# A change to a kernel

A Trainium2 kernel in raw Bass. Each change is traced through the code before it is run; then its result is given, and at the end why.

## The inputs

The reference program's inputs, by name, type and shape:

~~~text
L0_attn_u: float32 [8, 512, 128]
L0_attn_dt: float32 [64]
L0_attn_A: float32 [64]
L0_attn_Bmat: float32 [128, 64]
L0_attn_C: float32 [64, 128]
L0_attn_D: float32 [128]
L0_attn_norm_w: float32 [128]
L0_ffn_w_red: float32 [128, 16]
L0_ffn_wg: float32 [8, 16]
L0_ffn_W1: float32 [8, 128, 256]
L0_ffn_b1: float32 [8, 256]
L0_ffn_W2: float32 [8, 256, 128]
L0_ffn_b2: float32 [8, 128]
L0_c: float32 [8, 128]
L0_wmod: float32 [128, 768]
L1_attn_Wq: float32 [1024, 128]
L1_attn_Wk: float32 [1024, 128]
L1_attn_Wv: float32 [1024, 128]
L1_attn_Wlr: float32 [32, 128]
L1_attn_Wbeta: float32 [32, 128]
L1_attn_Wo: float32 [128, 1024]
L1_attn_W_in_init: float32 [1, 64, 16, 64]
L1_attn_W_out_init: float32 [1, 64, 16, 64]
L1_ffn_Wg: float32 [128, 8]
L1_ffn_W1: float32 [8, 128, 512]
L1_ffn_b1: float32 [8, 512]
L1_ffn_W2: float32 [8, 512, 128]
L1_ffn_b2: float32 [8, 128]
L1_c: float32 [8, 128]
L1_wmod: float32 [128, 768]
~~~

## The kernel

This version passes the check below. Parts that the changes do not touch are left out, as marked.

~~~python
from contextlib import ExitStack
import concourse.bass as bass
from concourse import mybir
ALU = mybir.AluOpType
ACT = mybir.ActivationFunctionType
AX_X = mybir.AxisListType.X
F32 = mybir.dt.float32
BF16 = mybir.dt.bfloat16
I32 = mybir.dt.int32
ds = bass.ds
P = 128
B, L, C = 8, 512, 128
BP = B // 2
# ... lines 14 to 19 stand in the diff
F0 = 256
F1 = 512
CAP = 256
H, D = 16, 64
HP = H // 2
HD = H * D
TILES0 = T + E
GRP = 4
ACT_TILES = 5
FRONT_NORMS = ((0, 0), (0, 1), (0, 2), (0, 3), (1, 0), (1, 1), (1, 2), (1, 3))
LN_EPS, RMS_EPS = 1e-5, 1e-6
BASE_LR, BASE_WD = 0.001, 0.9
# ... lines 32 to 40 left out
        self.outer, self.per = self.base + self.k, per
# ... lines 42 to 49 left out
def program(nc, A):
    ctx = ExitStack()
    with ctx:
# ... lines 53 to 62 left out
        w_o = sb("w_o", [P, HP * C])
        small = sb("small", [P, 512])
        masks = sb("masks", [P, 4 * P], BF16)
        before, before_own, all_ones, own_ones = (masks[:, n * P:(n + 1) * P] for n in range(4))
# ... lines 67 to 71 left out
        def view(at, n, dt=F32):
            v = arena[:, at:at + n]
            return v if dt is F32 else v.bitcast(dt)
        sums, var, rstd = small[:, 0:T], small[:, 32:32 + T], small[:, 64:64 + T]
# ... lines 76 to 79 left out
        psum = ctx.enter_context(nc.psum_tensor("psum", [P, 4096], F32))
        ps = [psum[:, 1024 * i:1024 * (i + 1)] for i in (0, 2, 1, 3)]
# ... lines 82 to 143 left out
        qk = [view(2048 * u, 2048) for u in range(2)]
# ... lines 145 to 150 left out
        zs = [view(zs_at + 2048 * u, 2048) for u in range(2)]
        wd, lr = view(19456, 1024), view(20480, 1024)
        eye = view(eye_at, D)
# ... lines 154 to 156 left out
        w_in = [view(23552 + 2048 * bp, 1024) for bp in range(BP)]
        w_out = [view(24576 + 2048 * bp, 1024) for bp in range(BP)]
        y_gated = small[:, 128:256]
        z_max = small[:, 256:288]
        z_sum, z_rec = ([small[:, 288 + 64 * k + 32 * u:320 + 64 * k + 32 * u] for u in range(2)] for k in range(2))
# ... lines 162 to 179 left out
        pe_z, pe_a, pe_vt, pe_kt, pe_pv, pe_pq, pe_pk, pe_pt, pe_ow, pe_wt, pe_gout, pe_y, pe_gin = (
            sem("pe_" + n) for n in ("z", "a", "vt", "kt", "pv", "pq", "pk", "pt", "ow", "wt", "gout", "y", "gin"))
        w_set, eye_set = sem("w_set"), sem("eye_set")
        z_maxed, z_added, pa_done, s_done, am_done = (sem(n) for n in ("z_maxed", "z_added", "pa_done", "s_done", "am_done"))
        z_centered, z_summed, pk_norm, pq_norm, silu_q, silu_k, g_done, wout_new, y_scaled, win_new = (
            sem(n) for n in ("z_centered", "z_summed", "pk_norm", "pq_norm", "silu_q", "silu_k", "g_done", "wout_new", "y_scaled", "win_new"))
        z_exp, vT_out, tanh_q, tanh_k, vtok_out, ktok_out, ptok_out, oT_out, woutT_out = (
            sem(n) for n in ("z_exp", "vT_out", "tanh_q", "tanh_k", "vtok_out", "ktok_out", "ptok_out", "oT_out", "woutT_out"))
# ... lines 188 to 205 left out
        def tiles(ap, i, n=NC):
# ... lines 207 to 209 left out
        def over_tiles(ap, n=NC):
            return ap.unsqueeze(1).to_broadcast([P, n, C])
# ... lines 212 to 214 left out
        def after(eng, sem, n):
            if n > 0:
                eng.wait_ge(sem, n)
# ... lines 218 to 227 left out
        def _(sp):
            col = lambda v: v.rearrange("(a b) -> a b", b=1)
            row = lambda v: v.rearrange("(a b) -> a b", a=1)
            def load_x(bp):
                for be in range(2):
                    sp.dma_start(x_sb[be * CH:(be + 1) * CH, bp * W8:(bp + 1) * W8].rearrange("p (t c) -> p t c", c=C),
                                 A["L0_attn_u"][2 * bp + be].rearrange("(t p) c -> p t c", p=CH)).then_inc(x_in[bp], 16)
# ... lines 235 to 237 left out
            for be in range(2):
                half = slice(be * S, be * S + S)
                sp.dma_start(dt2[half], col(A["L0_attn_dt"])).then_inc(dt_in, 16)
                sp.dma_start(a2[half], col(A["L0_attn_A"])).then_inc(dt_in, 16)
# ... lines 242 to 244 left out
            sp.dma_start(normw, col(A["L0_attn_norm_w"])).then_inc(a0_in, 16)
            for be in range(2):
                sp.dma_start(cmat[be * S:be * S + S], A["L0_attn_C"]).then_inc(a0_in, 16)
            sp.dma_start(d_bc, row(A["L0_attn_D"]).to_broadcast([P, C])).then_inc(a0_in, 16)
# ... lines 249 to 256 left out
            sp.dma_start(b1a, A["L0_ffn_b1"].rearrange("(a e) f -> a (e f)", a=1).to_broadcast([P, E * F0])).then_inc(f0_w, 16)
            sp.dma_start(b2a, A["L0_ffn_b2"].rearrange("(a e) f -> a (e f)", a=1).to_broadcast([P, E * C])).then_inc(f0_w, 16)
            for n, w in enumerate(("Wq", "Wk", "Wv")):
                sp.dma_start(w_qkv[:, n * HD:(n + 1) * HD], A[f"L1_attn_{w}T"]).then_inc(a1_w, 16)
            wo4 = A["L1_attn_WoT"].rearrange("(j e r d) c -> e r d j c", e=2, r=2, d=D)
            for q in range(2):
                for r in range(2):
                    sp.dma_start(w_o[r * D:(r + 1) * D, q * 512:(q + 1) * 512].rearrange("d (j c) -> d j c", c=C),
                                 wo4[q ^ r, r]).then_inc(a1_w, 16)
            def load_w_in(bp):
                for be in range(2):
                    half = slice(be * 512, be * 512 + 512)
                    for r in range(2):
                        sp.dma_start(w_in[bp][r * D:(r + 1) * D, half].rearrange("d (p c) -> d p c", c=D),
                                     A["W_inT"].rearrange("(p r) d c -> r d p c", r=2)[r]).then_inc(w_set, 16)
            def load_w_out(bp):
                for be in range(2):
                    half = slice(be * 512, be * 512 + 512)
                    for r in range(2):
                        for g in range(2):
                            for q in range(2):
                                sp.dma_start(w_out[bp][q * D:(q + 1) * D, half].rearrange("d (g j r c) -> d g r j c", g=2, r=2, c=D)[:, g, r],
# ... lines 279 to 306 left out
            for n in range(2 * BP):
                r0 = P + n * NC * P
                sp.dma_start(y_dram[r0:r0 + NC * P, :].rearrange("(t p) c -> p t c", p=P),
                             hT[:, T * P:(T + 1) * P].unsqueeze(1).to_broadcast([P, NC, C])).then_inc(y_zeroed, 16)
# ... lines 311 to 313 left out
            sp.dma_start(b2b, A["L1_ffn_b2"].rearrange("(a e) f -> a (e f)", a=1).to_broadcast([P, E * C])).then_inc(f1_b, 16)
# ... lines 315 to 336 left out
            for b in range(B):
                bp, be = divmod(b, 2)
                sp.wait_ge(x_final, bp + 1)
                sp.dma_start(A["out"][b].rearrange("(t p) c -> p t c", p=CH),
                             x_sb[be * CH:(be + 1) * CH, bp * W8:(bp + 1) * W8].rearrange("p (t c) -> p t c", c=C)
# ... lines 342 to 345 left out
        def _(pool):
# ... lines 347 to 358 left out
            chain.link(pool.memset(before_own[0:CH, CH:P], 0.0))
            chain.link(pool.memset(own_ones[0:CH, CH:P], 0.0))
            chain.link(pool.memset(own_ones[CH:P, 0:CH], 0.0))
# ... lines 362 to 368 left out
            chain.link(pool.memset(batch_bit[0:CH], 0.0))
            chain.link(pool.memset(batch_bit[CH:P], 1.0))
# ... lines 371 to 407 left out
            pool.tensor_copy(eye[0:D, :], ident[0:D, 0:D])
            pool.tensor_copy(eye[D:P, :], ident[D:P, D:P]).then_inc(eye_set, 1)
# ... lines 410 to 413 left out
            def decay(w, k, t, done):
                w4 = w[t % BP].rearrange("r (b p c) -> r b p c", b=2, c=D)
                d4 = wd[:, tile_of(t) * 32:tile_of(t) * 32 + 32].rearrange("r (b k p) -> r k b p", b=2, k=2)[:, k]
                pool.tensor_tensor(w4, w4, d4.unsqueeze(3).to_broadcast([P, 2, HP, D]), ALU.mult).then_inc(done, 1)
            def decay_out(t):
                pool.wait_ge(pe_ow, t + 1)
                after(pool, wout_new, t - 3)
                decay(w_out, 1, t, wout_dec)
            def decay_in(t):
                pool.wait_ge(pe_z, 2 * t + 2)
                after(pool, win_new, t - 3)
                decay(w_in, 0, t, win_dec)
            def rate(x, k, t, done):
                x3 = x.rearrange("r (h d) -> r h d", d=D)
                pool.tensor_tensor(x3, x3, lr[:, tile_of(t) * 32 + k * H:tile_of(t) * 32 + k * H + H].unsqueeze(2).to_broadcast([P, H, D]),
                                   ALU.mult).then_inc(done, 1)
            def scale_v(t):
                pool.wait_ge(vtok_out, t + 1)
                pool.wait_ge(group_rates, t // BP + 1)
                rate(v_tok[t % 2], 1, t, v_scaled)
            def scale_k(t):
                pool.wait_ge(ktok_out, t + 1)
# ... lines 436 to 441 stand in the diff
            def make_g(t):
                pool.wait_ge(am_done, t + 1)
                pool.tensor_tensor(g_tok, g_tok, p_tok, ALU.mult).then_inc(g_done, 1)
            def add_y(t):
                pool.wait_ge(y_scaled, t + 1)
                x = x_sb[:, tile_of(t) * C:(tile_of(t) + 1) * C]
                pool.tensor_tensor(x, x, y_gated, ALU.add).then_inc(x_added, 1)
            for i in range(-1, T + 1):
                if 0 <= i - 1 < T:
# ... lines 451 to 469 stand in the diff
            finish(pool, 5)
            pool.wait_ge(h_stored[0], 96)
            def fetch_rows(e):
                pool.wait_ge(x_turned, e + (TILES0 // GRP + 1))
                apart(pool)
                for t in range(2):
                    pool.indirect_dma_start(gx1[e % 2][:, t * C:(t + 1) * C], None, h_dram[1][:, :], rows_of(ids_i, e + E * t),
                                            bounds_check=B * L - 1, oob_is_err=False).then_inc(gathered[e % 2], 16)
            def scatter_rows(e, t):
                pool.indirect_dma_start(y_dram[:, :], rows_of(ids_i, e + (2 * E + E * t)), o1_st[e % 2][:, t * C:(t + 1) * C], None,
                                        bounds_check=P + 2 * B * L - 1, oob_is_err=False).then_inc(y_scattered[e % 2], 16)
# ... lines 481 to 502 left out
        def _(act):
            act.wait_ge(c_in, 32)
            act.activation(cth, ct, ACT.Tanh, scale=0.5).then_inc(cond_tanh, 1)
            act.wait_ge(dt_in, 64)
            act.activation(dt_terms[:, 0:1], dt2, ACT.Exp, scale=-1.0).then_inc(a0_exp, 1)
            act.wait_ge(a0_par, 1)
            act.activation(decay, dt_terms[:, 3:4], ACT.Exp, scale=-1.0).then_inc(a0_exp, 1)
            act.wait_ge(consts_made, 1)
            def root(k, bp):
                a, b = bp * NC, (bp + 1) * NC
                act.wait_ge(fr_var[k], bp + 1)
                act.activation(rstd[:, a:b], var[:, a:b], ACT.Sqrt, bias=ln_eps, scale=1.0 / C).then_inc(fr_std[k], 1)
            def norm(k, bp):
                act.wait_ge(fr_rates[k], bp + 1)
                after(act, fr_turned[k], bp - 1)
                for t in range(ACT_TILES):
                    n = bp * NC + t
                    last = act.activation(xn[k][bp % 2][:, t * C:(t + 1) * C], x_sb[:, n * C:(n + 1) * C], ACT.Identity,
                                          scale=rstd[:, n:n + 1], bias=sums[:, n:n + 1])
# ... lines 522 to 529 left out
            def first_hT(bp):
                act.wait_ge(cols_set, 1)
                act.wait_ge(fr_turned[0], bp + 1)
                for be in range(2):
                    b = 2 * bp + be
                    last = act.activation(hT[:, bp * W8 + be * L:bp * W8 + (be + 1) * L], ps[bp % 2][:, be * L:(be + 1) * L], ACT.Identity,
                                          scale=mod_cols[0][:, b:b + 1], bias=mod_cols[0][:, B + b:B + b + 1])
                last.then_inc(fr_hT[0], 1)
                after(act, a0_up, bp)
                for be in range(2):
                    b = 2 * bp + be
                    last = act.activation(sq[:, be * L:(be + 1) * L], ps[bp % 2][:, be * L:(be + 1) * L], ACT.Square,
                                          scale=mod_cols[0][:, b:b + 1], bias=mod_cols[0][:, B + b:B + b + 1])
                last.then_inc(a0_sq, 1)
            def rms_root(bp):
                act.wait_ge(a0_up, bp + 1)
                after(act, a0_scaled, bp - 1)
                act.activation(rms[bp % 2], ps[2][:, L:2 * L], ACT.Sqrt, bias=rms_eps, scale=1.0 / C).then_inc(a0_rms, 1)
            def spread_states(bp):
# ... lines 549 to 551 left out
                for be in range(2):
                    half = slice(be * S, be * S + S)
                    last = act.activation(xs[u][half, :].rearrange("r (t e n) -> r t e n", e=2, n=CH)[:, :, be, :],
                                          states[u][half, :].rearrange("r (t n) -> r t n", n=CH), ACT.Copy)
                last.then_inc(a0_spread, 1)
            def second_hT(bp):
                act.wait_ge(fr_turned[1], bp + 1)
                for be in range(2):
                    b = 2 * bp + be
                    last = act.activation(hT[:, bp * W8:(bp + 1) * W8].rearrange("c (t e n) -> c e t n", e=2, n=CH)[:, be],
                                          ps[0][:, be * L:(be + 1) * L].rearrange("c (t n) -> c t n", n=CH), ACT.Identity,
                                          scale=mod_cols[0][:, 2 * B + b:2 * B + b + 1], bias=mod_cols[0][:, 3 * B + b:3 * B + b + 1])
# ... lines 564 to 615 left out
            act.activation(e_exp, shifted, ACT.Exp).then_inc(ex_done, 1)
# ... lines 617 to 620 left out
            def normalise():
                act.wait_ge(fr_var[0], BP + 1)
                act.activation(rstd, var, ACT.Sqrt, bias=ln_eps, scale=1.0 / C).then_inc(fr_std[0], 1)
                act.wait_ge(fr_rates[0], BP + 1)
                with act.Fori(0, BP) as bp:
                    for t in range(ACT_TILES):
                        last = act.activation(xc[:, ds(bp * W8 + t * C, C)], x_sb[:, ds(bp * W8 + t * C, C)], ACT.Identity,
                                              scale=rstd[:, ds(bp * NC + t, 1)], bias=sums[:, ds(bp * NC + t, 1)])
# ... lines 629 to 644 left out
            def group_norm(c):
                act.wait_ge(group_rated, c + 1)
                after(act, group_turned, c)
                for bp in range(BP):
                    t = bp * NC + c
                    last = act.activation(group_x[:, bp * C:(bp + 1) * C], x_sb[:, t * C:(t + 1) * C], ACT.Identity,
                                          scale=group_rstd[:, bp:bp + 1], bias=group_bias[:, bp:bp + 1])
                last.then_inc(group_normed, 1)
            def group_hT_out(c):
                act.wait_ge(group_turned, c + 1)
                for b in range(B):
                    bp, be = divmod(b, 2)
                    at = (bp * NC + c) * P + be * CH
                    last = act.activation(hT[:, at:at + CH], ps[1][:, 512 + b * CH:512 + (b + 1) * CH], ACT.Identity,
                                          scale=mod_cols[1][:, b:b + 1], bias=mod_cols[1][:, B + b:B + b + 1])
                last.then_inc(group_hT, 1)
            def group_tanh_of(c):
                act.wait_ge(group_tok, c + 1)
                after(act, group_summed, c)
                act.activation(t_tok, ps[1 if c else 0][:, 512:768], ACT.Tanh, scale=0.5).then_inc(group_tanh, 1)
# ... lines 665 to 668 left out
            def v_tok_out(t):
                act.wait_ge(pe_vt, t + 1)
                after(act, pe_gout, t - 1)
                act.activation(by_pairs(v_tok[t % 2]), by_halves(ps[1]), ACT.Copy).then_inc(vtok_out, 1)
            def q_tanh(t):
                act.wait_ge(pe_pq, t + 1)
                after(act, silu_q, t)
                act.activation(th[0], ps[1], ACT.Tanh, scale=0.5).then_inc(tanh_q, 1)
            def k_tanh(t):
                act.wait_ge(pe_pk, t + 1)
                after(act, silu_k, t)
                act.activation(th[1], ps[3], ACT.Tanh, scale=0.5).then_inc(tanh_k, 1)
# ... lines 681 to 687 stand in the diff
                after(act, pe_gout, t)
                act.activation(by_pairs(p_tok), by_halves(ps[3]), ACT.Copy).then_inc(ptok_out, 1)
            def k_tok_out(t):
                act.wait_ge(pe_kt, t + 1)
                after(act, pe_gin, t)
                act.activation(by_pairs(k_tok), by_halves(ps[2]), ACT.Copy).then_inc(ktok_out, 1)
            def by_pairs(x):
                return x.rearrange("r (p k d) -> r k p d", k=2, d=D)
            def by_halves(x):
                return x.rearrange("r (k p d) -> r k p d", k=2, d=D)
            def w_outT_out(t):
                act.wait_ge(pe_wt, t + 1)
                after(act, pe_a, t)
                act.activation(w_outT, ps[2], ACT.Copy).then_inc(woutT_out, 1)
            def oT_of(t):
                act.wait_ge(pe_ow, t + 1)
                after(act, pe_y, t)
                act.activation(oT, ps[0], ACT.Copy).then_inc(oT_out, 1)
            group_root(0)
            group_norm(0)
# ... lines 708 to 720 stand in the diff
                if 0 <= i + 1 < T:
# ... lines 722 to 738 stand in the diff
                if i % 4 == 3 and i // 4 + 2 < NC:
                    group_norm(i // 4 + 2)
            finish(act, 4)
            normalise()
            out_of_turn()
            act.wait_ge(oh_done, 2)
            act.activation(pr1, sh1, ACT.Exp).then_inc(ex_done, 1)
            finish(act, 5)
            g0 = TILES0 // GRP
            act.wait_ge(f1_b, 48)
            with act.Fori(0, E // 2) as i:
# ... lines 750 to 757 left out
            for bp in range(BP):
                act.wait_ge(y_in[bp], 32)
                for t in range(NC):
                    at = (2 * bp + 1) * W8 + t * C
                    last = act.activation(back1[:, at:at + C], back1[:, at:at + C], ACT.Copy,
                                          scale=wk[:, T + bp * NC + t:T + bp * NC + t + 1])
# ... lines 764 to 766 left out
        def _(dve):
            chain = Chain(dve, dve_step)
            def measure(k, bp):
# ... lines 770 to 782 left out
                chain.link(dve.tensor_tensor(diff, s3[:, 1, :], s3[:, 4, :], ALU.subtract))
                chain.link(dve.tensor_tensor(diff, diff, diff, ALU.mult))
                dve.scalar_tensor_tensor(var[:, a:b], diff, C / 4.0, both, ALU.mult, ALU.add).then_inc(fr_var[k], 1)
            def rates(k, bp):
                a, b = bp * NC, (bp + 1) * NC
                dve.wait_ge(fr_std[k], bp + 1)
                chain.link(dve.reciprocal(rstd[:, a:b], rstd[:, a:b]))
                dve.scalar_tensor_tensor(sums[:, a:b], sums[:, a:b], -0.5, rstd[:, a:b], ALU.mult, ALU.mult).then_inc(fr_rates[k], 1)
            def hold_gate(l, j):
                g = mod[l][:, :].rearrange("p (b j c) -> p b j c", j=6, c=C)[:, :, j, :]
                for half in (slice(0, 2), slice(2, 4)):
                    h = g[:, half]
# ... lines 795 to 799 left out
            def scale_up(bp):
                dve.wait_ge(a0_rms, bp + 1)
                dve.reciprocal(rms[bp % 2], rms[bp % 2]).then_inc(a0_rec, 1)
# ... lines 803 to 822 left out
            for l in range(2):
                dve.tensor_scalar(st[l].rearrange("k (b n) -> k b n", n=CH),
                                  cth[:, 8 * l:8 * l + 8].unsqueeze(2).to_broadcast([P, B, CH]), 0.5, None, ALU.mult
# ... lines 826 to 828 left out
            chain.link(dve.reciprocal(dts, dt_terms[:, 1:2]))
# ... lines 830 to 839 left out
            chain.link(dve.tensor_copy(a_bc, decay.to_broadcast([P, L])))
# ... lines 841 to 850 left out
            dve.tensor_reduce(wg_t[0:E, 0:1], wg_n[0:E, :], AX_X, ALU.add).then_inc(gw, 1)
# ... lines 852 to 857 left out
            chain.link(dve.reciprocal(wg_t[0:E, 2:3], wg_t[0:E, 1:2]))
# ... lines 859 to 888 left out
            def logits_out(f, dst):
                dve.wait_ge(lg_mm, f + 1)
                at = 0 if f else L
                dve.tensor_copy(dst, ps[2][:, at:at + T * E]).then_inc(lg_out, 1)
            te = lambda ap: ap.rearrange("p (t e) -> p t e", e=E)
            over_e = lambda ap: ap.unsqueeze(2).to_broadcast([P, ap.shape[1], E])
            over_t = lambda ap, n=T: ap.unsqueeze(1).to_broadcast([P, n, ap.shape[1]])
# ... lines 896 to 898 left out
            chain.link(dve.tensor_reduce(mx, te(logits), AX_X, ALU.max))
            chain.link(dve.tensor_tensor(te(shifted), te(logits), over_e(mx), ALU.subtract))
            chain.link(dve.scalar_tensor_tensor(te(pick), te(shifted), 0.0, over_t(first_w), ALU.is_equal, ALU.mult))
            dve.tensor_reduce(m2, te(pick), AX_X, ALU.max).then_inc(oh_done, 1)
# ... lines 903 to 906 left out
            chain.link(dve.tensor_reduce(e_sum, te(e_exp), AX_X, ALU.add))
            chain.link(dve.reciprocal(score, e_sum))
# ... lines 909 to 913 left out
            chain.link(dve.tensor_tensor(rank, cum, totals, ALU.subtract))
# ... lines 915 to 917 left out
            chain.link(dve.tensor_tensor(c3, cnt.unsqueeze(2).to_broadcast([P, E, T]), over_t(edges, E), ALU.is_gt))
            chain.link(dve.tensor_reduce(n_tiles[:, 0:E], c3, AX_X, ALU.add))
            chain.link(dve.tensor_tensor_scan(t_end[:, 0:E], ones_f[:, 0:E], n_tiles[:, 0:E], 0.0, ALU.mult, ALU.add))
            chain.link(dve.tensor_tensor(t_start[:, 0:E], t_end[:, 0:E], n_tiles[:, 0:E], ALU.subtract))
# ... lines 922 to 924 left out
            chain.link(dve.tensor_reduce(slot_f, te(rank), AX_X, ALU.add))
# ... lines 926 to 930 left out
            chain.link(dve.tensor_tensor(c3, iota_t.unsqueeze(2).to_broadcast([P, 40, E]), over_t(t_end[:, 0:E], 40), ALU.is_ge))
            chain.link(dve.tensor_reduce(t_exp_f, c3, AX_X, ALU.add))
# ... lines 933 to 940 left out
            chain.link(dve.tensor_tensor(t3, over_t(iota_t), tile_f.unsqueeze(2).to_broadcast([P, T, 40]), ALU.is_equal))
            dve.tensor_tensor(r3[:, :, 0, :], t3, tile_no.unsqueeze(2).to_broadcast([P, T, 40]), ALU.mult)
            dve.tensor_scalar(r3[:, :, 1, :], t3, part_no, None, ALU.mult).then_inc(rhs_ready, 1)
            with dve.Fori(0, T // 8) as i:
                dve.tensor_tensor(r_hot[:, ds(i * (8 * P), 8 * P)].rearrange("p (t s) -> p t s", s=P), over_t(iota_b[:, 0:P], 8),
                                  row_f[:, ds(i * 8, 8)].unsqueeze(2).to_broadcast([P, 8, P]), ALU.is_equal).then_inc(hot_made, 1)
# ... lines 947 to 996 left out
            def group_take(c):
                b3 = back[c % 2].rearrange("p (b c) -> p b c", c=C)
                of_tiles = score.rearrange("p (b t) -> p b t", t=NC)[:, :, c].unsqueeze(2).to_broadcast([P, BP, C])
# ... lines 1000 to 1014 left out
            def group_rate(c):
                dve.wait_ge(group_std, c + 1)
                chain.link(dve.reciprocal(group_rstd, group_rstd))
                mv = group_mv.rearrange("p (b k) -> p b k", k=2)
                dve.scalar_tensor_tensor(group_bias, mv[:, :, 0], -1.0, group_rstd, ALU.mult, ALU.mult).then_inc(group_rated, 1)
            def group_rates_out(c):
                dve.wait_ge(group_summed, c + 1)
                sums_of = ps[1 if c else 0]
                dve.tensor_scalar(wd.rearrange("r (b t g) -> r b t g", b=BP, t=NC)[:, :, c, :],
                                  sums_of[:, 768:896].rearrange("r (b g) -> r b g", b=BP), BASE_WD * 0.5 / CH, BASE_WD * 0.5, ALU.mult, ALU.add)
                for k in range(2):
                    f = BASE_LR * (0.25, 0.5)[k]
                    last = dve.tensor_scalar(lr.rearrange("r (b t k h) -> r b t k h", b=BP, t=NC, k=2)[:, :, c, k, :],
                                             sums_of[:, 512:640].rearrange("r (b k h) -> r b k h", b=BP, k=2)[:, :, k, :],
                                             f / CH, f, ALU.mult, ALU.add)
                last.then_inc(group_rates, 1)
            h3 = lambda ap: ap.rearrange("r (h d) -> r h d", d=D)
            def q_silu(t):
                dve.wait_ge(tanh_q, t + 1)
                after(dve, pe_z, 2 * t - 2)
                dve.scalar_tensor_tensor(qk[t % 2][:, 0:1024], th[0], 1.0, ps[1], ALU.add, ALU.mult).then_inc(silu_q, 1)
            def k_silu(t):
                dve.wait_ge(tanh_k, t + 1)
                after(dve, pe_z, 2 * t - 2)
                after(dve, pe_kt, t - 1)
# ... lines 1040 to 1061 stand in the diff
                after(dve, pe_gin, t)
                dve.tensor_tensor(g_tok, p_tok, ps[0], ALU.mult).then_inc(pa_done, 1)
            def mean(t):
                dve.wait_ge(pa_done, t + 1)
                dve.tensor_reduce(s_sum, h3(g_tok), AX_X, ALU.add).then_inc(s_done, 1)
            def difference(t):
                dve.wait_ge(s_done, t + 1)
                dve.tensor_tensor(h3(g_tok), h3(ps[0]), s_sum.unsqueeze(2).to_broadcast([P, H, D]), ALU.subtract).then_inc(am_done, 1)
            def update_out(t):
                dve.wait_ge(pe_gout, t + 1)
                dve.wait_ge(wout_dec, t + 1)
                dve.tensor_tensor(w_out[t % BP], w_out[t % BP], ps[1], ALU.add).then_inc(wout_new, 1)
            def update_in(t):
                dve.wait_ge(pe_gin, t + 1)
                dve.wait_ge(win_dec, t + 1)
                dve.tensor_tensor(w_in[t % BP], w_in[t % BP], ps[0], ALU.add).then_inc(win_new, 1)
            def gate_y(t):
                dve.wait_ge(pe_y, t + 1)
                after(dve, x_added, t)
                dve.tensor_tensor(y_gated, ps[1][:, 0:C], mod_of(1, t % BP, GA), ALU.mult).then_inc(y_scaled, 1)
            group_take(0)
            group_measure(0)
            group_rate(0)
# ... lines 1085 to 1105 stand in the diff
                if i >= 0 and i % 4 == 0 and i // 4 + 2 < NC:
# ... lines 1107 to 1130 stand in the diff
                s3 = stats.rearrange("p (t s) -> p s t", s=6)
                total, diff, both = sums, spread[:, T:2 * T], spread[:, 2 * T:3 * T]
                dve.tensor_tensor(total, s3[:, 1, :], s3[:, 4, :], ALU.add)
                dve.tensor_tensor(both, s3[:, 2, :], s3[:, 5, :], ALU.add)
                chain.link(dve.tensor_tensor(diff, s3[:, 1, :], s3[:, 4, :], ALU.subtract))
                chain.link(dve.tensor_tensor(diff, diff, diff, ALU.mult))
                dve.scalar_tensor_tensor(var, diff, C / 4.0, both, ALU.mult, ALU.add).then_inc(fr_var[0], 1)
                dve.wait_ge(fr_std[0], BP + 1)
                chain.link(dve.reciprocal(rstd, rstd))
                dve.scalar_tensor_tensor(total, total, -0.5, rstd, ALU.mult, ALU.mult).then_inc(fr_rates[0], 1)
                dve.wait_ge(fr_rates[0], BP + 1)
# ... lines 1142 to 1161 left out
            chain.link(dve.tensor_reduce(mx, te(lg1), AX_X, ALU.max))
            dve.tensor_tensor(te(sh1), te(lg1), over_e(mx), ALU.subtract).then_inc(oh_done, 1)
            dve.wait_ge(ex_done, 2)
            chain.link(dve.tensor_reduce(e_sum, te(pr1), AX_X, ALU.add))
            chain.link(dve.reciprocal(e_sum, e_sum))
            chain.link(dve.tensor_tensor(te(pr1), te(pr1), over_e(e_sum), ALU.mult))
            top = [slot_f, tile_f]
            for k in range(2):
                hot = oh1[:, k * 256:(k + 1) * 256]
                chain.link(dve.tensor_reduce(top[k], te(pr1), AX_X, ALU.max))
                chain.link(dve.tensor_tensor(te(sh1), te(pr1), over_e(top[k]), ALU.is_equal))
                chain.link(dve.tensor_tensor(te(sh1), te(sh1), over_t(first_w), ALU.mult))
                chain.link(dve.tensor_reduce(m2, te(sh1), AX_X, ALU.max))
# ... lines 1175 to 1180 left out
            chain.link(dve.reciprocal(row_f, row_f))
# ... lines 1182 to 1187 left out
            chain.link(dve.tensor_reduce(k3(own_t), sums_over_c(own), AX_X, ALU.add))
            chain.link(dve.tensor_reduce(k3(both_t), sums_over_c(both), AX_X, ALU.add))
            chain.link(dve.tensor_tensor(off1, both_t, own_t, ALU.subtract))
# ... lines 1191 to 1198 left out
            chain.link(dve.tensor_tensor(o4[:, 1, :, :], o4[:, 1, :, :], cnt1[:, 0:E].unsqueeze(1).to_broadcast([P, BP, E]), ALU.add))
# ... lines 1200 to 1205 left out
            chain.link(dve.tensor_reduce(pos, te(scr1), AX_X, ALU.add))
# ... lines 1207 to 1217 left out
            for j, tile in enumerate((first, second)):
                last = dve.tensor_tensor(r6[:, :, j, :], numbers.rearrange("p (t m) -> p t m", m=2 * E),
                                         tile.unsqueeze(2).to_broadcast([P, 2 * T, 2 * E]), ALU.mult)
            last.then_inc(rhs_ready, 1)
            dve.wait_ge(h_stored[0], 96)
            with dve.Fori(0, 2 * T // 8) as n:
                dve.tensor_tensor(pos_hot[:, ds(n * (8 * P), 8 * P)].rearrange("p (t s) -> p t s", s=P), over_t(iota_b[:, 0:P], 8),
                                  row1[:, ds(n * 8, 8)].unsqueeze(2).to_broadcast([P, 8, P]), ALU.is_equal).then_inc(hot_made, 1)
# ... lines 1226 to 1257 left out
            for bp in range(BP):
                dve.wait_ge(y_in[bp], 32)
                b3 = [back1[:, (2 * bp + k) * W8:(2 * bp + k + 1) * W8].rearrange("p (t c) -> p t c", c=C) for k in range(2)]
                chain.link(dve.tensor_tensor(b3[0], b3[0], wk[:, bp * NC:(bp + 1) * NC].unsqueeze(2).to_broadcast([P, NC, C]),
# ... lines 1262 to 1268 left out
        def _(pe):
            def rows_half(r):
                return slice(r * CH, r * CH + CH)
            def columns(l):
                pe.wait_ge(wm_in[l], 16)
                pe.wait_ge(cond_spread, l + 1)
                for k, j in enumerate((CA, SA, CB, SB)):
                    mm = pe.matmul(ps[1][:, k * B:(k + 1) * B], wm[l][:, j * C:(j + 1) * C],
                                   st[l].rearrange("k (b n) -> k b n", n=CH)[:, :, 0], start=True, stop=True)
# ... lines 1278 to 1283 left out
            def turn_rows(k, bp, out):
                pe.wait_ge(fr_normed[k], bp + 1)
                pe.wait_ge(fr_normed_too[k], bp + 1)
                for t in range(NC):
                    for be in range(2):
                        mm = pe.transpose(out[:, be * L + t * CH:be * L + (t + 1) * CH], xn[k][bp % 2][rows_half(be), t * C:(t + 1) * C],
# ... lines 1290 to 1306 left out
            def back_and_gate(bp):
                pe.wait_ge(fr_hT[1], bp + 1)
                for t in range(NC):
                    at = (bp * NC + t) * P
                    for r in range(2):
                        mm = pe.transpose(ps[1][:, r * L + t * CH:r * L + (t + 1) * CH], hT[rows_half(r), at:at + P],
# ... lines 1313 to 1447 left out
            def group_tokens(c):
                pe.wait_ge(group_hT, c + 1)
                for bp in range(BP):
                    at = (bp * NC + c) * P
                    mm = pe.matmul(ps[1 if c else 0][:, 512 + bp * 64:512 + (bp + 1) * 64], hT[:, at:at + P], w_lb, start=True, stop=True)
                mm.then_inc(group_tok, 1)
            def group_sum(c):
# ... lines 1455 to 1458 left out
                for x in range(2):
                    for be in range(2):
                        mm = pe.matmul(out[half(x), 768:896].rearrange("r (b e g) -> r b e g", b=BP, e=2)[:, :, be, :],
                                       own_f[:, be * CH:(be + 1) * CH], t3[:, :, 32 + 16 * x:48 + 16 * x], start=True, stop=True)
                mm.then_inc(group_summed, 1)
            def project(t, j, bank, done):
                at = tile_of(t) * P
                for p in range(HP):
                    mm = pe.matmul(ps[bank][:, p * P:(p + 1) * P], w_qkv[:, j * HD + p * P:j * HD + (p + 1) * P], hT[:, at:at + P],
                                   start=True, stop=True)
                mm.then_inc(done, 1)
            def half(q):
                return slice(q * D, q * D + D)
            def col(*at):
                n = 0
                for k, size in at:
                    n = n * size + k
                return slice(n * D, n * D + D)
# ... lines 1477 to 1482 left out
            def pairs(js):
                for j in js:
                    for be in range(2):
                        for e in range(2):
                            for r in range(2):
                                yield j, e, be, r, r ^ e, 2 * j + e, slot(r, j)
            def turn_halves(out, of, at):
                for n in range(HP):
                    for r in range(2):
                        mm = pe.transpose(out[:, col((r, 2), (n, HP))], of[half(r), at(n):at(n) + P], eye[half(r), :])
                return mm
            def states_turn(t):
                for j in range(4):
                    for be in range(2):
                        for q in range(2):
                            at = (be * 8 + 2 * j) * D
                            mm = pe.transpose(ps[2][:, col((q, 2), (j, 4), (be, 2))], w_out[t % BP][half(q), at:at + P], eye[half(q), :])
# ... lines 1500 to 1506 stand in the diff
            def y_of(t):
                pe.wait_ge(oT_out, t + 1)
                for n in range(HP):
                    mm = pe.matmul(ps[1][:, 0:C], oT[:, n * P:(n + 1) * P], w_o[:, n * C:(n + 1) * C], start=(n == 0), stop=(n == HP - 1))
                mm.then_inc(pe_y, 1)
            def grad_in(t):
                pe.wait_ge(g_done, t + 1)
                pe.wait_ge(k_scaled, t + 1)
                for j, e, be, r, q, p, s in heads(range(4)):
                    mm = pe.matmul(ps[0][half(r), col((be, 2), (p, HP))], k_tok[half(be), col((p, HP), (r, 2))],
                                   g_tok[half(be), col((r, 2), (j, 4), (q, 2))], start=True, stop=True)
                mm.then_inc(pe_gin, 1)
            def grad_out(t):
                pe.wait_ge(ptok_out, t + 1)
                pe.wait_ge(v_scaled, t + 1)
                for j, e, be, r, q, p, s in heads(range(4)):
                    mm = pe.matmul(ps[1][half(q), col((be, 2), (j, 4), (r, 2))], p_tok[half(be), col((r, 2), (j, 4), (q, 2))],
                                   v_tok[t % 2][half(be), col((p, HP), (r, 2))], start=True, stop=True)
                mm.then_inc(pe_gout, 1)
            def k_turn(t):
                pe.wait_ge(silu_k, t + 1)
                turn_halves(ps[2], qk[t % 2], lambda p: 1024 + p * P).then_inc(pe_kt, 1)
            def p_turn(t):
                pe.wait_ge(pk_norm, t + 1)
                turn_halves(ps[3], zs[t % 2], lambda n: slot(n // 4, n % 4) * 256 + P).then_inc(pe_pt, 1)
            def v_turn(t):
                pe.wait_ge(vT_out, t + 1)
                turn_halves(ps[1], vT[t % 2], lambda p: p * P).then_inc(pe_vt, 1)
            def a_of(t):
                pe.wait_ge(woutT_out, t + 1)
                pe.wait_ge(oT_out, t + 1)
                for j, e, be, r, q, p, s in heads(range(4)):
                    mm = pe.matmul(ps[0][half(be), col((r, 2), (j, 4), (q, 2))], vT[t % 2][half(r), col((p, HP), (be, 2))],
                                   w_outT[half(r), col((q, 2), (j, 4), (be, 2))], start=True, stop=True)
                mm.then_inc(pe_a, 1)
            def logits_of(t, jh):
                after(pe, win_new, t - 3)
                x4 = qk[t % 2].rearrange("r (k p b n) -> r k p b n", k=2, p=HP, b=2)
                for j, e, be, r, q, p, s in pairs((2 * jh, 2 * jh + 1)):
# ... lines 1546 to 1551 stand in the diff
            pe.wait_ge(wlb_in, 32)
            pe.wait_ge(own_set, 1)
            group_turn(0)
# ... lines 1555 to 1562 stand in the diff
                    pe.wait_ge(silu_q, i)
# ... lines 1564 to 1574 stand in the diff
                    project(i - 1, 2, 0, pe_pv)
                if i < T:
                    after(pe, silu_q, i if i == 1 else 0)
                    after(pe, vtok_out, i - 1 if i == 2 else 0)
# ... lines 1579 to 1638 stand in the diff
                    after(pe, oT_out, i - 1)
# ... lines 1640 to 1645 stand in the diff
            pe.wait_ge(rhs_ready, 3)
            pe.matmul(ps[3][:, 0:512], before_own, ohb1, start=True, stop=True)
            pe.matmul(ps[3][:, 512:1024], own_ones, ohb1, start=True, stop=True)
            pe.wait_ge(lg_out, 2)
            pe.matmul(ps[2][:, 0:512], all_ones, ohb1, start=True, stop=True).then_inc(cnt_done, 1)
            pe.wait_ge(rhs_ready, 4)
            for t in range(2 * T):
                if t % 8 == 0:
                    pe.wait_ge(hot_made, T // 8 + t // 8 + 1)
                mm = pe.matmul(ps[0][:, 0:32], pos_hot[:, t * P:(t + 1) * P], rhs1[:, t * 32:(t + 1) * 32],
                               start=(t == 0), stop=(t == 2 * T - 1))
# ... lines 1657 to 1695 left out
def layouts(inputs):
# ... lines 1697 to 1702 left out
    heads = [[2 * p + x for p in range(HP)] + [H + 4 * (2 * g + j) + 2 * (x ^ r) + r for g in range(2) for j in range(2) for r in range(2)]
             for x in range(2)]
    a["L1_rate_cols"] = np.ascontiguousarray(a["L1_attn_WbetaT"][:, heads[0] + heads[1]])
    w_in, w_out = np.asarray(inputs["L1_attn_W_in_init"])[0], np.asarray(inputs["L1_attn_W_out_init"])[0]
    a["L0_ffn_w_redT"] = t(inputs["L0_ffn_w_red"], 1, 0)
    a["L1_b1_cols"] = t(np.asarray(inputs["L1_ffn_b1"]).reshape(E, F1 // P, P), 2, 0, 1).reshape(P, -1)
    a["W_inT"] = t(w_in, 1, 2, 0)
# ... lines 1710 to 1723 left out
~~~

## The check

Each version is built for the chip and then run in the instruction-level simulator with its race detector on. The run must end, and the outputs must be finite and agree with the reference within bounds. A version can fail by a data race, a semaphore race, a deadlock, NaN or inf, wrong values, a read of memory that it has not written, or a refusal by the build. The simulator fills memory that was never written with NaN and refuses most reads of bytes that still belong to an earlier tile. The race detector takes semaphore waits and drains, with what follows from them, as order. Queue order serves between TensorE's matmuls and transposes, except in the row-tile case below; on another engine it does not order a compute instruction's write after an earlier compute instruction's read, whatever the distance. It also counts as data races, when nothing orders them, two engines on one PSUM bank and 32-partition quadrant, reads included; two matmuls from different row tiles of one tiling mode into one bank and quadrant; and two Pool instructions in which different Q7 cores both read or both write the same 16 partitions, the cores being counted from each operand's start partition. A wait on an engine's compute instruction covers its earlier compute instructions. Most reads of SBUF or PSUM bytes last written under another tensor's name are refused, padding included.

## Change 1, to the kernel above

~~~diff
--- before.py
+++ after.py
@@ -14,6 +14,7 @@
 CH = 64
 NC = L // CH
 T = BP * NC
+TU = T - BP
 W8 = NC * C
 S = 64
 E = 8
@@ -436,6 +437,10 @@
                 rate(k_tok, 0, t, k_scaled)
             def normalise_p(t, k, done):
                 pool.wait_ge(z_summed, t + 1)
+                if t >= TU:
+                    z3 = zs[t % 2][:, 0:1024].rearrange("r (h n) -> r h n", n=CH)
+                    pool.tensor_tensor(z3, z3, z_rec[t % 2][:, 0:16].unsqueeze(2).to_broadcast([P, 16, CH]), ALU.mult).then_inc(done, 1)
+                    return
                 z4 = zs[t % 2].rearrange("r (s k b n) -> r s k b n", s=8, k=2, b=2)[:, :, k]
                 r3 = z_rec[t % 2].rearrange("r (s k b) -> r s k b", s=8, k=2)[:, :, k]
                 pool.tensor_tensor(z4, z4, r3.unsqueeze(3).to_broadcast([P, 8, 2, CH]), ALU.mult).then_inc(done, 1)
@@ -451,19 +456,19 @@
                     add_y(i - 1)
                 if i + 13 < T:
                     gather_back(i + 13)
-                if 0 <= i < T:
+                if 0 <= i < TU:
                     decay_out(i)
-                if 0 <= i < T:
+                if 0 <= i < TU:
                     scale_k(i)
                 if 0 <= i + 1 < T:
                     normalise_p(i + 1, 0, pq_norm)
-                if 0 <= i < T:
+                if 0 <= i < TU:
                     decay_in(i)
-                if 0 <= i < T:
+                if 0 <= i < TU:
                     make_g(i)
-                if 0 <= i + 1 < T:
+                if 0 <= i + 1 < TU:
                     normalise_p(i + 1, 1, pk_norm)
-                if 0 <= i + 1 < T:
+                if 0 <= i + 1 < TU:
                     scale_v(i + 1)
             finish(pool, 4)
             add_shift(1, SB)
@@ -681,7 +686,7 @@
             def exponentials(t, jh):
                 z = zs[t % 2][:, jh * 1024:(jh + 1) * 1024]
                 act.wait_ge(z_centered, 2 * t + jh + 1)
-                act.activation(z, z, ACT.Exp, scale=0.5).then_inc(z_exp, 1)
+                act.activation(z, z, ACT.Exp, scale=0.5).then_inc(z_exp, 1 if t < TU else 2)
             def p_tok_out(t):
                 act.wait_ge(pe_pt, t + 1)
                 after(act, g_done, t)
@@ -708,13 +713,13 @@
             group_root(1)
             group_hT_out(0)
             for i in range(-1, T + 1):
-                if 0 <= i - 1 < T:
+                if 0 <= i - 1 < TU:
                     v_tok_out(i - 1)
                 if i % 4 == 0 and i // 4 + 1 < NC:
                     group_hT_out(i // 4 + 1)
-                if i % 4 == 1 and i // 4 + 1 < NC:
+                if i % 4 == 1 and i // 4 + 1 < NC - 1:
                     group_tanh_of(i // 4 + 1)
-                if 0 <= i < T:
+                if 0 <= i < TU:
                     v_out(i)
                 if 0 <= i < T:
                     exponentials(i, 0)
@@ -722,17 +727,17 @@
                     q_tanh(i + 1)
                 if i == -1:
                     group_tanh_of(0)
-                if 0 <= i - 1 < T:
+                if 0 <= i - 1 < TU:
                     k_tok_out(i - 1)
-                if 0 <= i < T:
+                if 0 <= i < TU:
                     exponentials(i, 1)
-                if 0 <= i + 1 < T:
+                if 0 <= i + 1 < TU:
                     k_tanh(i + 1)
-                if 0 <= i - 1 < T:
+                if 0 <= i - 1 < TU:
                     w_outT_out(i - 1)
                 if 0 <= i - 1 < T:
                     oT_of(i - 1)
-                if 0 <= i - 1 < T:
+                if 0 <= i - 1 < TU:
                     p_tok_out(i - 1)
                 if i % 4 == 2 and i // 4 + 2 < NC:
                     group_root(i // 4 + 2)
@@ -1040,22 +1045,24 @@
                 dve.scalar_tensor_tensor(qk[t % 2][:, 1024:2048], th[1], 1.0, ps[3], ALU.add, ALU.mult).then_inc(silu_k, 1)
             def maxima(t, jh):
                 dve.wait_ge(pe_z, 2 * t + jh + 1)
-                dve.tensor_reduce(z_max[:, 16 * jh:16 * jh + 16], h3(ps[2 + jh]), AX_X, ALU.max).then_inc(z_maxed, 1)
+                dve.tensor_reduce(z_max[:, 16 * jh:16 * jh + 16], h3(ps[2 + jh]), AX_X, ALU.max).then_inc(z_maxed, 1 if t < TU else 2)
             def centre(t, jh):
                 dve.wait_ge(z_maxed, 2 * t + jh + 1)
-                after(dve, pe_pt, t - 1)
+                after(dve, pe_pt, min(t - 1, TU))
                 after(dve, pe_ow, t - 1)
                 dve.tensor_tensor(h3(zs[t % 2][:, jh * 1024:(jh + 1) * 1024]), h3(ps[2 + jh]),
-                                  z_max[:, 16 * jh:16 * jh + 16].unsqueeze(2).to_broadcast([P, 16, CH]), ALU.subtract).then_inc(z_centered, 1)
+                                  z_max[:, 16 * jh:16 * jh + 16].unsqueeze(2).to_broadcast([P, 16, CH]), ALU.subtract
+                                  ).then_inc(z_centered, 1 if t < TU else 2)
             def add_up(t, jh):
                 dve.wait_ge(z_exp, 2 * t + jh + 1)
                 dve.tensor_reduce(z_sum[t % 2][:, 16 * jh:16 * jh + 16], h3(zs[t % 2][:, jh * 1024:(jh + 1) * 1024]), AX_X, ALU.add
-                                  ).then_inc(z_added, 1)
+                                  ).then_inc(z_added, 1 if t < TU else 2)
             def invert(t):
                 dve.wait_ge(z_added, 2 * t + 2)
-                after(dve, pk_norm, t - 1)
+                after(dve, pk_norm, min(t - 1, TU))
                 after(dve, pq_norm, t - 1)
-                dve.reciprocal(z_rec[t % 2], z_sum[t % 2]).then_inc(z_summed, 1)
+                n = 32 if t < TU else 16
+                dve.reciprocal(z_rec[t % 2][:, 0:n], z_sum[t % 2][:, 0:n]).then_inc(z_summed, 1)
             def weigh(t):
                 dve.wait_ge(pe_a, t + 1)
                 dve.wait_ge(ptok_out, t + 1)
@@ -1085,21 +1092,21 @@
             group_take(1)
             group_measure(1)
             for i in range(-3, T):
-                if 0 <= i < T:
+                if 0 <= i < TU:
                     mean(i)
-                if 0 <= i < T:
+                if 0 <= i < TU:
                     difference(i)
                 if 0 <= i + 2 < T:
                     maxima(i + 2, 0)
                 if 0 <= i < T:
                     gate_y(i)
-                if i >= 0 and i % 4 == 0 and i // 4 + 1 < NC:
+                if i >= 0 and i % 4 == 0 and i // 4 + 1 < NC - 1:
                     group_rates_out(i // 4 + 1)
-                if 0 <= i + 2 < T:
+                if 0 <= i + 2 < TU:
                     maxima(i + 2, 1)
                 if 0 <= i + 2 < T:
                     centre(i + 2, 0)
-                if 0 <= i + 2 < T:
+                if 0 <= i + 2 < TU:
                     centre(i + 2, 1)
                 if i % 4 == 3 and i // 4 + 3 < NC:
                     group_take(i // 4 + 3)
@@ -1107,24 +1114,24 @@
                     group_measure(i // 4 + 2)
                 if i >= 0 and i % 4 == 1 and i // 4 + 2 < NC:
                     group_rate(i // 4 + 2)
-                if 0 <= i < T:
+                if 0 <= i < TU:
                     update_in(i)
                 if 0 <= i + 3 < T:
                     q_silu(i + 3)
                 if 0 <= i + 2 < T:
                     add_up(i + 2, 0)
-                if 0 <= i + 3 < T:
+                if 0 <= i + 3 < TU:
                     k_silu(i + 3)
                 if i == -3:
                     group_rates_out(0)
                     group_rate(1)
-                if 0 <= i + 2 < T:
+                if 0 <= i + 2 < TU:
                     add_up(i + 2, 1)
-                if 0 <= i < T:
+                if 0 <= i < TU:
                     update_out(i)
                 if 0 <= i + 2 < T:
                     invert(i + 2)
-                if 0 <= i + 1 < T:
+                if 0 <= i + 1 < TU:
                     weigh(i + 1)
             finish(dve, 4)
             def normalising():
@@ -1500,7 +1507,7 @@
                 mm.then_inc(pe_wt, 1)
             def states_q(t):
                 for j, e, be, r, q, p, s in pairs(range(4)):
-                    at = s * 256 + be * D
+                    at = s * 256 + be * D if t < TU else s * 128 + be * D
                     mm = pe.matmul(ps[0][half(r), col((q, 2), (j, 4), (be, 2))], w_out[t % BP][half(q), col((be, 2), (j, 4), (r, 2))],
                                    zs[t % 2][half(q), at:at + D], start=True, stop=True)
                 mm.then_inc(pe_ow, 1)
@@ -1546,6 +1553,13 @@
                     out = ps[2 + jh].rearrange("r (s k b n) -> r s k b n", s=4, k=2, b=2)[half(q), s % 4, :, be, :]
                     mm = pe.matmul(out, w_in[t % BP][half(r), col((be, 2), (p, HP))], x4[half(r), :, p, be, :], start=True, stop=True)
                 mm.then_inc(pe_z, 1)
+            def last_logits(t):
+                after(pe, win_new, t - 3)
+                for j, e, be, r, q, p, s in pairs(range(4)):
+                    at = p * P + be * D
+                    mm = pe.matmul(ps[2][half(q), col((s, 8), (be, 2))], w_in[t % BP][half(r), col((be, 2), (p, HP))],
+                                   qk[t % 2][half(r), at:at + D], start=True, stop=True)
+                mm.then_inc(pe_z, 2)
             pe.wait_ge(a1_w, 16 * 7)
             pe.wait_ge(w_set, 16 * 80)
             pe.wait_ge(eye_set, 1)
@@ -1555,8 +1569,11 @@
             pe.wait_ge(group_hT, 1)
             for i in range(T + 3):
                 if i >= 3:
-                    after(pe, vtok_out, min(i - 1, T))
-                    after(pe, wout_new, i - 3 if i == T + 2 else 0)
+                    after(pe, vtok_out, min(i - 1, TU))
+                    if i > TU + 1:
+                        pe.wait_ge(silu_q, min(i, T))
+                        pe.wait_ge(wout_new, min(i - 3, TU))
+                        pe.wait_ge(y_scaled, i - 3)
                     y_of(i - 3)
                 c = i // 4 + 1 if i % 4 and i // 4 + 1 < NC else 0
                 if c and i < 3:
@@ -1564,11 +1581,11 @@
                     after(pe, vtok_out, i - 1)
                 if c and i % 4 == 1:
                     group_turn(c)
-                if c and i % 4 == 2:
+                if c and c < NC - 1 and i % 4 == 2:
                     group_tokens(c)
-                if c and i % 4 == 3:
+                if c and c < NC - 1 and i % 4 == 3:
                     group_sum(c)
-                if 1 <= i <= T:
+                if 1 <= i <= TU:
                     after(pe, group_rates, 1 if i == 1 else 0)
                     after(pe, vT_out, i - 1 if i == 2 else 0)
                     after(pe, am_done, i - 2)
@@ -1579,60 +1596,57 @@
                     after(pe, y_scaled, i - 2)
                     if c and i % 4 == 1:
                         pe.wait_ge(group_hT, c + 1)
-                    if c and i % 4 == 2:
+                    if c and c < NC - 1 and i % 4 == 2:
                         pe.wait_ge(group_tanh, c + 1)
-                    if c and i % 4 == 3:
+                    if c and c < NC - 1 and i % 4 == 3:
                         pe.wait_ge(group_rates, c + 1)
                     project(i, 0, 1, pe_pq)
                 if i == 0:
                     group_tokens(0)
-                if i >= 3:
-                    if i <= T:
+                if 3 <= i < TU + 3:
+                    if i <= TU:
                         pe.wait_ge(vT_out, i)
                     else:
                         pe.wait_ge(am_done, i - 2)
                     grad_in(i - 3)
-                if 2 <= i < T + 2:
-                    if i <= T:
-                        pe.wait_ge(z_centered, 2 * i - 1)
-                    else:
-                        pe.wait_ge(oT_out, i - 2)
-                        pe.wait_ge(woutT_out, i - 2)
+                if 2 <= i < TU + 2:
+                    pe.wait_ge(z_centered, 2 * i - 1)
                     k_turn(i - 2)
-                if i < T:
+                if i < TU:
                     after(pe, z_centered, 2 * i)
                     project(i, 1, 3, pe_pk)
                 if i == 0:
                     group_sum(0)
                 if 2 <= i < T + 2:
-                    pe.wait_ge(ktok_out, i - 1)
+                    if i < TU + 2:
+                        pe.wait_ge(ktok_out, i - 1)
                     after(pe, wout_new, i - 5)
-                    states_turn(i - 2)
+                    if i < TU + 2:
+                        states_turn(i - 2)
                     pe.wait_ge(pq_norm, i - 1)
                     after(pe, vT_out, i if i == 2 else 0)
-                    after(pe, win_new, i - 2)
+                    after(pe, win_new, min(i - 2, TU))
+                    if i > TU + 2:
+                        pe.wait_ge(oT_out, i - 2)
                     states_q(i - 2)
-                if i >= 3:
-                    if i < T:
-                        pe.wait_ge(silu_q, i + 1)
-                    else:
-                        pe.wait_ge(y_scaled, i - 2)
+                if 3 <= i < TU + 3:
+                    pe.wait_ge(silu_q, i + 1)
                     grad_out(i - 3)
-                if 2 <= i < T + 2:
-                    if i < T:
+                if 2 <= i < TU + 2:
+                    if i < TU:
                         pe.wait_ge(silu_k, i + 1)
-                    elif i == T:
-                        pe.wait_ge(z_centered, 2 * T)
+                    elif i == TU:
+                        pe.wait_ge(z_centered, 2 * TU)
                     else:
                         pe.wait_ge(ptok_out, i - 2)
                     p_turn(i - 2)
                     a_of(i - 2)
-                if 1 <= i <= T:
+                if 1 <= i <= TU:
                     if i < 3:
                         pe.wait_ge(silu_q, i + 1)
                     after(pe, wout_new, i - 2)
                     v_turn(i - 1)
-                if i < T:
+                if i < TU:
                     after(pe, z_centered, i if i == 1 else 0)
                     pe.wait_ge(silu_q, i + 1)
                     pe.wait_ge(silu_k, i + 1)
@@ -1640,6 +1654,11 @@
                     logits_of(i, 0)
                     after(pe, ptok_out, i - 1)
                     logits_of(i, 1)
+                elif i < T:
+                    pe.wait_ge(silu_q, i + 1)
+                    pe.wait_ge(oT_out, i - 1)
+                    pe.wait_ge(z_centered, 2 * i)
+                    last_logits(i)
             finish(pe, 4)
             pe.wait_ge(gw, 55)
             turn_and_gate(wg1)
~~~

### Trace

Step 1. Hunks in order.
- Constants: `TU = T - BP`. B=8, so BP=4, NC=8, T=32, TU=28.
- Pool `normalise_p`: for t >= 28 it multiplies `zs[t % 2][:, 0:1024]` by `z_rec[:, 0:16]`.
- Pool loop: `decay_out`, `scale_k`, `decay_in`, `make_g`, the `pk_norm` half and `scale_v` stop at 28.
- ACT: `z_exp` rises by 2 from t=28. The k, v, p and w_outT copies stop at 28, and `group_tanh_of(7)` goes.
- DVE: `z_maxed`, `z_centered` and `z_added` rise by 2 from 28. The `pe_pt` and `pk_norm` waits are capped at 28, and `invert` covers 16 columns.
- DVE loop: the jh=1 half, updates, `k_silu`, `weigh`, `mean`, `difference` and `group_rates_out(7)` stop.
- PE `states_q`: slot pitch in `zs` is 128 instead of 256 for t >= 28.
- PE `last_logits`: new, writes `ps[2]`, raises `pe_z` by 2.
- PE loop: guards and waits reworked, with `last_logits(i)` for i = 28..31.

Step 2. Do the doubled counts meet their waits? After t=27 `pe_z` is 56, and `last_logits(28)` makes it 58. `maxima(28, 0)` waits for 57. `z_maxed` becomes 58 against a wait of 57, and `z_centered` and `z_exp` likewise. `invert(28)` waits on `z_added` >= 2*28+2 = 58, and `add_up(28, 0)` supplies 56+2. At t=31 every one of these reaches 64, and `invert(31)` asks for 64. The counts agree.

Step 3. Are there waits for increments that no longer come? `pk_norm`, `pe_pt`, `vtok_out`, `win_new` and `wout_new` each end at 28. `after(dve, pk_norm, min(t - 1, TU))` asks at most 28. `after(pe, vtok_out, min(i - 1, TU))` and `pe.wait_ge(wout_new, min(i - 3, TU))` do too. `after(pe, wout_new, i - 5)` reaches 28 at i=33. `after(pe, win_new, t - 3)` in `last_logits` reaches 28 at t=31. `pe.wait_ge(ktok_out, i - 1)` is guarded by i < 30, so it asks 28 at most. None is out of reach.

Step 4. Is there a cycle at the seam? PE trip 28 runs `y_of(25)`, `project(27)` for v, `project(28)` for q, `grad_in(25)`, `k_turn(26)`, `states_turn(26)`, `states_q(26)`, `grad_out(25)`, `p_turn(26)`, `a_of(26)`, `v_turn(27)` and `last_logits(28)`. The last waits on `silu_q` 29, `oT_out` 27 and `z_centered` 56. `oT_of(26)` follows `states_q(26)` of the same trip, and `centre(27, 1)` needs only `logits_of(27, 1)` from trip 27.
On trip 29 `grad_out(26)` wants `silu_q` 30. DVE trip 26 gives it after `gate_y(26)` (PE `y_of(26)`, start of trip 29) and `update_in(26)` (PE `grad_in(26)`, earlier in trip 29). On trip 30 `grad_in(27)` wants `am_done` 28, from DVE trip 27, whose `difference(27)` comes before `maxima(29, 0)`. On trip 31 `y_of(28)` wants `wout_new` 28, which follows `grad_out(27)` of trip 30. On trip 34 it wants `silu_q` 32, `wout_new` 28 and `y_scaled` 31, all from earlier work. The printed lines show no cycle.

Step 5. Does the compact layout agree between producer and consumer? `last_logits` writes `col((s, 8), (be, 2))`, column (2s+be)*64 = s*128+be*64. `centre(t, 0)` copies all 1024 columns of `ps[2]` to `zs[:, 0:1024]`. `normalise_p` scales 16 groups of 64, and `states_q` reads `s * 128 + be * D`. The rhs `p * P + be * D` equals the k=0 part of `(k p b n)` in `x4`. The values correspond.

Step 6. Are the new operands legal? Each output has 64 columns at 64-column offsets, so none crosses a 512-column bank. K is 64 rows at partition 0 or 64, and M is 64. The operand families are those of `logits_of`.

Step 7. Which bank and row tile does each matmul of `last_logits` use? `ps[2]` is psum columns 1024..2047, banks 2 and 3. The lhsT and rhs rows are `half(r)`, so r picks the row tile, and the output rows `half(q)` pick partitions 0-63 or 64-127. The bank is 2 + (s*128)//512 = 2 + s//4.
The body of `slot` (within lines 218 to 227) is left out, but the printed users bound it. `logits_of(t, jh)` takes j in (2jh, 2jh+1) and writes `ps[2 + jh]` at `s % 4`. `centre` puts that at `zs` column jh*1024, while `states_q` and `p_turn` read at `s * 256`. Hence s//4 = j//2.

Step 8. How did the old layout separate row tiles? With a pitch of 256, `s % 4` in {0,1} is one bank and {2,3} the other. For fixed r and j, e=0 and e=1 put row tile r's output in both partition halves of its slot. A bank shared by slots of r=0 and r=1 would then take both row tiles in the same quadrants, which the passing version cannot do without an ordering, and `logits_of` prints none. So each bank held one r. The other PE outputs show the same plan: `states_q` contracts `half(q)` into `col((q, 2), ...)`, and `a_of` contracts `half(r)` into `col((r, 2), ...)`.

Step 9. The new layout by hand, j=0, be=0, in the order `pairs` yields:
- e=0, r=0: row tile 0, q=0, partitions 0-63, bank 2.
- e=0, r=1: row tile 1, q=1, partitions 64-127, bank 2, since s//4 = 0 for r=1 too.
- e=1, r=0: row tile 0, q=1, partitions 64-127, bank 2.
- e=1, r=1: row tile 1, q=0, partitions 0-63, bank 2.
The second and third are adjacent, from different row tiles, in one bank and the same quadrants 2 and 3. The first and fourth meet likewise in quadrants 0 and 1. Columns differ, but the Trainium skill's PSUM page says different row tiles must not access one bank at the same time and that software must synchronise them.

Step 10. Does anything order them? `last_logits` has one `after` before the loop and one `then_inc(pe_z, 2)` after it, nothing between. Queue order between TensorE instructions does not serve across row tiles of one tiling mode in one bank and quadrant. For j = 2, 3 the same happens in bank 3. Tile t=28 already has it, and 29 to 31 repeat it.

Step 11. Other places, briefly. `states_q` for t >= 28 keeps bank = q for row tile q, so its output is clean. `last_logits(29)` overwrites `ps[2]` after `z_centered` >= 58, which covers `centre(28, 0)`; for t=28 the wait of 56 covers both halves of 27. `ktok_out` 27 was awaited in trip 28, so the ACT read of `ps[2]` is closed, and `oT_out` i-1 covers the earlier `w_outT_out` on ACT.

Step 12. Weighing. Counts, progress and values hold by the printed lines. The compact logits layout changes the bank from one row tile each to s//4, which mixes both row tiles in a bank and quadrant with no wait. This is independent of schedule and is met at the first `last_logits`. The only reliance is on the unseen `slot`, whose relevant property follows from its users. The forecast is a data race, a PSUM bank conflict between matmuls of different row tiles.

Verdict before the run: it fails with a data race (chance of passing: 4 in 100).

### Result

The version failed with a data race.

~~~text
PsumBankConflict: PSUM bank conflict (core 0): PE WRITE(psum) and the earlier PE WRITE(psum) both use PSUM bank 2, partitions 64-95, and nothing orders them: the earlier instruction is PE instruction #7589 and engine PE is only synchronized with PE instructions through #7523. PSUM collision: two Tensor Engine matmuls from different row tiles (stationary operands at SBUF partitions 64 and 0, tiling mode 64x64) write the same PSUM bank quadrant (partitions 64-127 and 64-127) without ordering. The PE array runs different row tiles of one tiling mode concurrently; on trn2 this is NRT error 1004 (PSUM_COLLISION) at 4 or more fp32 columns per matmul and silently wrong sums at 1-2 columns.
Prior Instruction I-14826 :  PE Matmult out=[dt.float32@psum_set+263424:[[4096, 64], [1, 64]]] in=[dt.float32@arena_set+2031616:[[31744, 64], [1, 64]], dt.float32@arena_set+2055168:[[31744, 64], [1, 64]]] start_tensor_calc=True stop_tensor_calc=True tile_size=(64, 64) tile_position=(64, 64) 
Current Instruction I-14827 :  PE Matmult out=[dt.float32@psum_set+263168:[[4096, 64], [1, 64]]] in=[dt.float32@arena_set+128:[[31744, 64], [1, 64]], dt.float32@arena_set+23616:[[31744, 64], [1, 64]]] start_tensor_calc=True stop_tensor_calc=True tile_size=(64, 64) tile_position=(0, 64) 
~~~

## Trying a fix

Step 9 found this: offsets 263424 and 263168 are `ps[2]` columns 256 and 0 at partition 64, so I-14826 (row tile 64) and I-14827 (row tile 0) share bank 2. The repair tried here gives each `r` its own bank and makes `states_q` read that order.

~~~diff
--- before.py
+++ after.py
@@ -1508,5 +1508,5 @@
             def states_q(t):
                 for j, e, be, r, q, p, s in pairs(range(4)):
-                    at = s * 256 + be * D if t < TU else s * 128 + be * D
+                    at = s * 256 + be * D if t < TU else (4 * r + j) * 128 + be * D
                     mm = pe.matmul(ps[0][half(r), col((q, 2), (j, 4), (be, 2))], w_out[t % BP][half(q), col((be, 2), (j, 4), (r, 2))],
                                    zs[t % 2][half(q), at:at + D], start=True, stop=True)
@@ -1558,5 +1558,5 @@
                 for j, e, be, r, q, p, s in pairs(range(4)):
                     at = p * P + be * D
-                    mm = pe.matmul(ps[2][half(q), col((s, 8), (be, 2))], w_in[t % BP][half(r), col((be, 2), (p, HP))],
+                    mm = pe.matmul(ps[2][half(q), col((r, 2), (j, 4), (be, 2))], w_in[t % BP][half(r), col((be, 2), (p, HP))],
                                    qk[t % 2][half(r), at:at + D], start=True, stop=True)
                 mm.then_inc(pe_z, 2)
~~~

Column (8r + 2j + be) * 64 puts r=0 in bank 2 and r=1 in bank 3, as `k_turn` and `states_turn` do in `ps[2]`. The 16 groups stay distinct, and `maxima`, `centre`, `add_up` and `normalise_p` treat them alike, so only `states_q` needs the same index. No count moves. The remaining risk is a second fault in the reworked waits of trips 28 to 34; the printed waits appear to cover each reuse of `ps[0]`, `ps[1]` and `zs`. Chance of passing: 87 in 100.

The patched version passed the check.

The run confirms that the reordered columns close the conflict and that the values still agree; it was a simulator run, and the patched version was not run on a chip. The patch cures the fault: each row tile now writes its own bank. It adds no wait and gives up nothing of the compact layout. Both patched lines were run together, and no printed place shows the same slip.

## Why change 1 failed

The rule that decides the case stands in the message and on the Trainium skill's PSUM page: different row tiles of one tiling mode must not write one bank and quadrant unordered. What protected these lines before was the pitch of 256 columns in `logits_of`: slots 0 and 1 filled one bank, 2 and 3 the next. A chip would be harmed: the page measured error 1004 at four or more fp32 columns, and these matmuls have 64.

The trace in hindsight. The trace's forecast was right, by the right cause. Step 9 decided it: its second and third matmuls are exactly the reported pair.

Steps 7 and 8 inferred the left-out `slot` from its users. The message bears that out for j=0, with slot 0 for r=0 and slot 2 for r=1.

Step 4, "`centre(27, 1)` needs only `logits_of(27, 1)` from trip 27", is false. It also waits for `pe_pt` 26 and `pe_ow` 26, that is `p_turn(25)` and `states_q(25)`, likewise of PE trip 27 and queued there before `logits_of(27, 1)`. On the DVE queue it also stands behind `gate_y(25)`, which waits for `y_of(25)` at the start of PE trip 28. No cycle follows, since all of these come before `last_logits(28)`, whose wait needs `centre(27, 1)`.

The patched version keeps all the counts and waits of the failing one, so its pass supports steps 2 to 4 in the simulator, apart from that sentence.

To carry over. When an output of row-tiled matmuls is packed more tightly in PSUM, recompute the bank and quadrant of each row tile from the new pitch. Two row tiles that used to fall in separate banks may now share one with nothing ordering them.
